# A change to a kernel

A Trainium2 kernel in raw Bass. Each change is traced through the code before it is run; then its result is given, and at the end why.

## The inputs

From the reference program:

~~~python
kernel_name = 'mk_adj_preln_d1_adj_256_a09931'
_drawn_inputs = setup_inputs
def setup_inputs(seed: int = 0):
    np.random.seed(seed)
    _w = jnp.asarray
    def _rec_inputs():
        import jax
        import jax.numpy as jnp
        _gk = jax.random.key(seed)
        x = -0.0006008 + 1.001 * jax.random.normal(jax.random.fold_in(_gk, 1), (8192, 256), jnp.float32)
        _a = jax.random.bernoulli(jax.random.fold_in(_gk, 2), 0.000488281, (8192, 8192))
        adj = _a.astype(jnp.int32)
        return x, adj
    x, adj = _rec_inputs()
    def _L0_gnn_setup():
        import jax, jax.numpy as jnp
        import numpy as np
        N, D_IN, D_OUT = (10000, 256, 256)
        key = jax.random.key(seed)
        k1, k2, k3, k4 = jax.random.split(key, 4)
        def xavier(k, shape, gain=1.414):
            fan_in, fan_out = (shape[0], shape[1])
            bound = gain * np.sqrt(6.0 / (fan_in + fan_out))
            return jax.random.uniform(k, shape, jnp.float32, -bound, bound)
        return {'input': jax.random.normal(k1, (N, D_IN), jnp.float32), 'adj': jax.random.randint(k2, (N, N), 0, 2, jnp.int32), 'M': N, 'W': xavier(k3, (D_IN, D_OUT)), 'b': jnp.zeros((D_OUT,), jnp.float32), 'a': xavier(k4, (D_OUT, 1))}
    _L0_gnn_all = _L0_gnn_setup()
    _L0_gnn_in = {k: v for k, v in _L0_gnn_all.items() if k in ('W', 'b', 'a', )}
    del _L0_gnn_all
    return {
        "x": x,
        "adj": adj,
        "L0_gnn_W": _L0_gnn_in["W"],
        "L0_gnn_b": _L0_gnn_in["b"],
        "L0_gnn_a": _L0_gnn_in["a"],
    }
def setup_inputs(seed=0):
    import zlib
    import numpy as np
    out = dict(_drawn_inputs(seed))
    spreads = {'L0_gnn_b': (0.0, 0.547)}
    factors = {}
    for name, (base, spread) in spreads.items():
        noise = np.random.default_rng([zlib.crc32(name.encode()), seed]).standard_normal(out[name].shape)
        drawn = base * np.exp(spread * noise) if base else spread * noise
        out[name] = jnp.asarray(drawn.astype(out[name].dtype))
    for name, factor in factors.items():
        out[name] = (out[name] * factor).astype(out[name].dtype)
    return out
~~~

## The kernel

This version passes the check below. Parts that the changes do not touch are left out, as marked.

~~~python
import concourse.bass as bass
from concourse import mybir
from contextlib import ExitStack
def gnn_layer(nc: bass.Bass, x: bass.AP, adj: bass.AP, W: bass.AP, b: bass.AP, a: bass.AP, out: bass.AP):
    f32, bf16, i32, u32 = mybir.dt.float32, mybir.dt.bfloat16, mybir.dt.int32, mybir.dt.uint32
    ALU, ACT, AX = mybir.AluOpType, mybir.ActivationFunctionType, mybir.AxisListType
    P = 128
    N, D = x.shape
    T = N // P
    DK = D // P
    HALF = N // 2
    NBLK = 8
    BW = N // NBLK
    BANK = 512
    NB = BW // BANK
    NCH = 4
# ... lines 17 to 23 stand in the diff
    NBATCH = T // BATCH
    QUAD = 4
    LAG = 2 * NBATCH
    GB = 8
    EXPMASK, MANT, EBIAS = 0x7F800000, 23, 127
    table = nc.dram_tensor("table", (N, TW), f32, kind="Internal").ap()
    erow = nc.dram_tensor("erow", (T, P), f32, kind="Internal").ap()
    x_b = x.rearrange("(n i p) d -> n p i d", p=P, i=BATCH)
# ... lines 32 to 36 left out
    with ExitStack() as ctx:
        def sb(name, shape, dt):
            return ctx.enter_context(nc.sbuf_tensor(name, shape, dt))
        def ps(name, shape, dt=f32):
            return ctx.enter_context(nc.psum_tensor(name, shape, dt))
        def sem(name):
            return ctx.enter_context(nc.semaphore(name))
        ident = sb("ident", [P, P], f32)
        shifts = sb("shifts", [P, NBLK, P], bf16)
        ones = sb("ones", [P, P], f32)
        base = sb("base", [P, NCH, 8], f32)
        w_sb = sb("w_sb", [P, DK, D], f32)
        bias = sb("bias", [P, D], f32)
# ... lines 50 to 53 left out
        deg = sb("deg", [P, T], f32)
        found = sb("found", [P, T], f32)
        vals = sb("vals", [P, 2, NF], f32)
        pos = sb("pos", [P, NF], u32)
        expo = sb("expo", [P, 2, NF], i32)
        col = sb("col", [P, NF], f32)
        key = sb("key", [P, 2, NF], f32)
# ... lines 61 to 80 stand in the diff
        var = sb("var", [P, BATCH], f32)
        std = sb("std", [P, BATCH], f32)
        rstd = sb("rstd", [P, BATCH], f32)
        nmr = sb("nmr", [P, BATCH], f32)
        h = sb("h", [P, 2, D], f32)
        hT = sb("hT", [P, 2, D], f32)
        zb = sb("zb", [P, 2, D], f32)
        th = sb("th", [P, 2, D], f32)
        junk = sb("junk", [P, D], f32)
        stage = sb("stage", [P, 2, QUAD, TW], f32)
        hsum = sb("hsum", [P, 2, QUAD], f32)
# ... lines 92 to 98 stand in the diff
        tlist = sb("tlist", [1, T], f32)
        tiles = sb("tiles", [1, T], i32)
        nflag = sb("nflag", [1, 1], f32)
# ... lines 102 to 110 stand in the diff
        x_in = [sem(f"x_in{p}") for p in range(2)]
        var_ready = sem("var_ready")
# ... lines 113 to 116 left out
        hT_ready = [sem(f"hT_ready{p}") for p in range(2)]
        z_psum = [sem(f"z_psum{p}") for p in range(2)]
        z_staged = [sem(f"z_staged{p}") for p in range(2)]
# ... lines 120 to 124 left out
        stage_free = [sem(f"stage_free{p}") for p in range(2)]
        adj_in = [[sem(f"adj_in{p}{i}") for i in range(2)] for p in range(2)]
# ... lines 127 to 141 stand in the diff
        list_ready = sem("list_ready")
        et_psum = sem("et_psum")
# ... lines 144 to 148 left out
        g_table = [sem(f"g_table{p}") for p in range(2)]
        g_nmax = sem("g_nmax")
        g_w = sem("g_w")
# ... lines 152 to 156 left out
        g_out = sem("g_out")
        g_stored = sem("g_stored")
# ... lines 159 to 187 stand in the diff
            return (k, 0) if par == 1 else (k - 1, 1)
        @block.sync
        def _(sp):
            sp.dma_start(w_sb[:, :, :], W.rearrange("(k p) d -> p k d", p=P)).then_inc(params_in, 16)
            sp.dma_start(bias[:, :], b.partition_broadcast(P)).then_inc(params_in, 16)
            sp.dma_start(avec[:, :], a.rearrange("d o -> (o d)").partition_broadcast(P)).then_inc(params_in, 16)
            with sp.Fori(0, T // 2) as k:
                for par in range(2):
                    for i in range(2):
                        sp.wait_ge(adj_free[par][i], free(k))
# ... lines 198 to 202 left out
            with sp.If(count > 0):
                for par in range(2):
                    sp.wait_ge(ot_out[par], 16 * (T // 2))
# ... lines 206 to 208 left out
                sp.sem_inc(g_stored, 1)
                with sp.Fori(0, count) as r:
                    tile = sp.value_load(tiles[0:1, bass.ds(r, 1)], min_val=0, max_val=T - 1)
                    sp.wait_ge(g_stored, free(r))
# ... lines 213 to 219 stand in the diff
                    sp.wait_ge(g_ot, r + 1)
                    sp.dma_start(out[bass.ds(tile * P, P), :], ot[:, 0, :]).then_inc(g_out, 16)
                    sp.wait_ge(g_out, 16 * (r + 1))
                    sp.sem_inc(g_stored, 1)
        @block.gpsimd
        def _(pool):
            for q in range(2):
# ... lines 227 to 243 stand in the diff
                                        channel_multiplier=1).then_inc(consts, 1)
            for n in range(NBATCH):
                for q in range(BATCH // QUAD):
                    g = n * (BATCH // QUAD) + q
                    pool.wait_ge(staged, g + 1)
                    pool.dma_start(table_q[g], stage[:, g % 2, :, :]).then_inc(stored, 16)
                    pool.wait_ge(stored, 16 * (g + 1))
                    pool.sem_inc(stage_free[g % 2], 1)
# ... lines 252 to 271 stand in the diff
        @block.scalar
        def _(act):
# ... lines 274 to 281 stand in the diff
                                         accum_out=halfdeg[:, i, bass.ds(2 * k + par, 1)])\
                      .then_inc(adj_free[par][i], 1)
            def relu(d, bp, hf, j):
# ... lines 285 to 291 stand in the diff
                m, u, q = 4 * (4 * d + 2 * bp + hf) + j // 2, j % 2, j // 4
# ... lines 293 to 299 stand in the diff
                act.wait_ge(dotted[u], free(m))
                nc.scalar.activation(th[:, u, :], zb[:, u, :], ACT.Tanh,
                                     accum_out=hsum[:, q, j % 4:j % 4 + 1]).then_inc(th_ready[u], 1)
            for u in range(2):
                act.sem_inc(h_ready[u], 1)
                act.sem_inc(z_staged[u], 1)
                act.sem_inc(th_ready[u], 1)
            with act.Fori(0, NBATCH // 2) as d:
                for bp in range(2):
# ... lines 309 to 311 left out
                    with act.Fori(0, 2) as hf:
                        relu(d, bp, hf, 0)
                        relu(d, bp, hf, 1)
                        for j in range(8):
                            stage_z(d, bp, hf, j)
                            if j + 2 < 8:
                                relu(d, bp, hf, j + 2)
# ... lines 319 to 346 stand in the diff
            count = act.value_load(ntiles[0:1, 0:1], min_val=0, max_val=T)
# ... lines 348 to 367 stand in the diff
                    for j in range(NBLK // 2):
                        for n in range(NB):
                            last = nc.tensor.matmul(packed[par][n][:, :], shifts[:, i * NBLK // 2 + j, :],
                                                    mask[:, par, i, j * BW + n * BANK:j * BW + (n + 1) * BANK],
                                                    start=(i == 0 and j == 0), stop=(i == 1 and j == NBLK // 2 - 1))
                    last.then_inc(mask_free[par][i], 1)
            def turn(d, bp, hf, j):
                m, u = 4 * (4 * d + 2 * bp + hf) + j // 2, j % 2
                pe.wait_ge(h_ready[u], ready(m))
                pe.wait_ge(hT_ready[u], free(m))
                for c in range(DK):
                    last = nc.tensor.transpose(pT[u][:, c * P:(c + 1) * P], h[:, u, c * P:(c + 1) * P], ident[:, :])
                last.then_inc(hT_psum[u], 1)
            def project(d, bp, hf, j):
                m, u = 4 * (4 * d + 2 * bp + hf) + j // 2, j % 2
# ... lines 383 to 389 stand in the diff
                for bp in range(2):
                    with pe.Fori(0, 2) as hf:
# ... lines 392 to 396 left out
                    pack(2 * d + bp, 0)
# ... lines 398 to 417 stand in the diff
                nc.tensor.transpose(pz[0][0:T, 0:P], escores[:, :], ident[:, :]).then_inc(et_psum, 1)
                with pe.Fori(0, count) as r:
# ... lines 420 to 428 stand in the diff
                        return last
                    pe.wait_ge(g_w, r + 1)
                    for q in range(NQ):
                        if q >= 2:
                            pe.wait_ge(g_wT[q % 2], NQ // 2 * r + q // 2)
                        for c in range(4):
                            last = nc.tensor.transpose(packed[q % 2][0][:, c * P:(c + 1) * P],
                                                       g_w_f[:, (4 * q + c) * P:(4 * q + c + 1) * P], ident[:, :])
                        last.then_inc(g_tr[q % 2], 1)
# ... lines 438 to 441 left out
        def _(dve):
            for par in range(2):
                dve.sem_inc(packed_free[par], 1)
# ... lines 445 to 455 stand in the diff
                chunks = [packed[par][c * CW // BANK][:, c * CW % BANK:c * CW % BANK + CW] for c in range(NCH)]
                for c in range(NCH):
                    v.max(out=vals[:, 0, 8 * c:8 * c + 8], in_=chunks[c])
                v.drain()
                for c in range(NCH):
                    last = v.max_index(out=pos[:, 8 * c:8 * c + 8], in_max=vals[:, 0, 8 * c:8 * c + 8],
                                       in_values=chunks[c])
                last.then_inc(packed_free[par], 1)
                v.tensor_single_scalar(expo[:, 0, :], vals[:, 0, :].bitcast(i32), EXPMASK, op=ALU.bitwise_and)
                v.drain()
                v.tensor_tensor(vals[:, 1, :], vals[:, 0, :], expo[:, 0, :].bitcast(f32), op=ALU.subtract)
                v.tensor_tensor(col[:, :], base[:, :, :].rearrange("p c e -> p (c e)"), pos[:, :], op=ALU.subtract)
                v.drain()
                v.tensor_single_scalar(expo[:, :, :], vals[:, :, :].bitcast(i32), MANT, op=ALU.logical_shift_right)
                v.drain()
                for o in range(2):
                    v.scalar_tensor_tensor(key[:, o, :], in0=expo[:, o, :], scalar=-float(BW), in1=col[:, :],
                                           op0=ALU.mult, op1=ALU.add)
                v.drain()
                v.scalar_tensor_tensor(key2[:, :], in0=vals[:, :, :].rearrange("p o f -> p (o f)"), scalar=0.0,
                                       in1=key[:, :, :].rearrange("p o f -> p (o f)"), op0=ALU.is_gt, op1=ALU.mult)
                v.drain()
                v.max(out=top[:, 0:8], in_=key2[:, :])
                v.drain()
                v.match_replace(out=key2[:, :], in_to_replace=top[:, 0:8], in_values=key2[:, :], imm_value=0.0)
                v.drain()
                v.max(out=top[:, 8:16], in_=key2[:, :])
# ... lines 483 to 496 stand in the diff
                dve.wait_ge(th_ready[u], free(m))
                nc.vector.tensor_tensor(zb[:, u, :], stage[:, q, j % 4, 0:D], bias[:, :],
                                        op=ALU.add).then_inc(zb_ready[u], 1)
            def dot_a(d, bp, hf, j):
                m, u, q = 4 * (4 * d + 2 * bp + hf) + j // 2, j % 2, j // 4
                dve.wait_ge(th_ready[u], ready(m))
                nc.vector.scalar_tensor_tensor(junk[:, :], in0=th[:, u, :], scalar=1.0, in1=avec[:, :],
                                               op0=ALU.mult, op1=ALU.mult,
                                               accum_out=escore[:, q, j % 4:j % 4 + 1]).then_inc(dotted[u], 1)
            def scores(d, bp, hf, q):
                nc.vector.drain()
                nc.vector.tensor_scalar(epen[:, q, :], hsum[:, q, :], 0.0, NEG, op0=ALU.is_equal, op1=ALU.mult)
# ... lines 509 to 515 stand in the diff
                    v = nc.vector
# ... lines 517 to 523 stand in the diff
                    v.tensor_tensor(var[:, :], stats[:, :, 2], stats[:, :, 5], op=ALU.add)
                    v.drain()
                    v.scalar_tensor_tensor(mdif[:, :], in0=mdif[:, :], scalar=0.25, in1=mdif[:, :],
                                           op0=ALU.mult, op1=ALU.mult)
                    v.tensor_scalar(var[:, :], var[:, :], 1.0 / D, EPS, op0=ALU.mult, op1=ALU.add)
                    v.drain()
                    v.tensor_tensor(var[:, :], var[:, :], mdif[:, :], op=ALU.add).then_inc(var_ready, 1)
                    dve.wait_ge(std_ready, 2 * d + bp + 1)
                    v.reciprocal(rstd[:, :], std[:, :])
                    v.drain()
                    v.scalar_tensor_tensor(nmr[:, :], in0=msum[:, :], scalar=-0.5, in1=rstd[:, :],
                                           op0=ALU.mult, op1=ALU.mult).then_inc(rstd_ready, 1)
                    with dve.Fori(0, 2) as hf:
                        copy_hT(d, bp, hf, 0)
                        copy_hT(d, bp, hf, 1)
                        for j in range(8):
# ... lines 540 to 543 left out
                            if j % 4 == 3:
# ... lines 545 to 603 stand in the diff
            v.drain()
            for g in range(T // 8):
                v.max(out=tlist[:, 8 * g:8 * g + 8], in_=tkey[:, :])
                v.drain()
                v.match_replace(out=tkey[:, :], in_to_replace=tlist[:, 8 * g:8 * g + 8], in_values=tkey[:, :],
                                imm_value=0.0)
                v.drain()
            v.tensor_scalar(tiles[:, :], tlist[:, :], -1.0, float(T), op0=ALU.mult, op1=ALU.add)
            v.drain().then_inc(list_ready, 1)
            dve.wait_ge(list_ready, 1)
            count = dve.value_load(ntiles[0:1, 0:1], min_val=0, max_val=T)
            with dve.If(count > 0):
                dve.wait_ge(et_psum, 1)
                v.tensor_copy(eT[:, :], pz[0][0:T, 0:P]).then_inc(et_ready, 1)
                with dve.Fori(0, count) as r:
                    dve.wait_ge(g_adj, 16 * (r + 1))
                    v.tensor_scalar(g_mask_f, g_mask_i, 0.0, NEG, op0=ALU.is_le, op1=ALU.mult)
                    v.drain()
# ... lines 622 to 635 stand in the diff
                            dve.wait_ge(g_mm[q % 2], NQ // 2 * r + q // 2)
# ... lines 637 to 643 stand in the diff
    import numpy as _np
# ... lines 645 to 656 left out
~~~

## The check

Each version is built for the chip and then run in the instruction-level simulator with its race detector on. The run must end, and the outputs must be finite and agree with the reference within bounds. A version can fail by a data race, a semaphore race, a deadlock, NaN or inf, wrong values, a read of memory that it has not written, or a refusal by the build. The simulator fills memory that was never written with NaN and refuses most reads of bytes that still belong to an earlier tile.

## Change 1, to the kernel above

~~~diff
--- before.py
+++ after.py
@@ -17,7 +17,11 @@
     CW = BW // NCH
     NF = NCH * 8
     K = 16
-    TW = D + 1
+    NG = 5
+    CAP = NG * P
+    LW = K + 2
+    TW = D + 2
+    ONE, E = D, D + 1
     NEG = -1e30
     EPS = 1e-5
     BATCH = 16
@@ -61,20 +65,35 @@
         key2 = sb("key2", [P, 2 * NF], f32)
         top = sb("top", [P, K], f32)
         junk16 = sb("junk16", [P, K], f32)
-        keys = sb("keys", [P, T, K], f32)
-        slots = sb("slots", [P, 2, K, TW], f32)
-        idx = sb("idx", [P, 2, K], u32)
-        pen = sb("pen", [P, 2, K], f32)
-        sc = sb("sc", [P, 2, K], f32)
-        rmax = sb("rmax", [P, 2, 1], f32)
-        nmax = sb("nmax", [P, 2, 1], f32)
-        wt = sb("wt", [P, 2, K], f32)
-        den = sb("den", [P, 2, 1], f32)
-        dmax = sb("dmax", [P, 2, 1], f32)
-        rden = sb("rden", [P, 2, 1], f32)
-        diag = sb("diag", [P, 2, K, P], f32)
+        lists = sb("lists", [P, T, LW], f32)
+        upto = sb("upto", [P, P], f32)
+        place = sb("place", [P, CAP], f32)
+        nth = sb("nth", [P, NG, K], f32)
+        number = sb("number", [P, P], f32)
+        ends = sb("ends", [P, 1], f32)
+        begun = sb("begun", [P, CAP], f32)
+        band = sb("band", [P, 2, CAP], f32)
+        which = sb("which", [P, 2, NG, K], f32)
+        edge = sb("edge", [P, NG, K], f32)
+        ekey = sb("ekey", [P, NG], f32)
+        idx = sb("idx", [P, 2, NG], u32)
+        owner = sb("owner", [P, 2, NG], f32)
+        slots = sb("slots", [P, 2, NG, TW], f32)
+        back = sb("back", [P, 2, NG, P], f32)
+        pen = sb("pen", [P, K], f32)
+        which_e = sb("which_e", [P, 2, NG, K], f32)
+        sc = sb("sc", [P, K], f32)
+        rmax = sb("rmax", [P, 1], f32)
+        nmax = sb("nmax", [P, 1], f32)
+        arg = sb("arg", [P, NG], f32)
+        wt = sb("wt", [P, 2, NG], f32)
+        wback = sb("wback", [P, 2, NG, P], f32)
+        dmax = sb("dmax", [P, 1], f32)
+        rden = sb("rden", [P, 1], f32)
         xt = sb("xt", [P, 2, D], f32)
         ot = sb("ot", [P, 2, D], f32)
+        xb = sb("xb", [P, 2, BATCH * D], f32)
+        xrows = xb[:, :, :].rearrange("p b (i d) -> p b i d", d=D)
         stats = sb("stats", [P, BATCH, 6], f32)
         msum = sb("msum", [P, BATCH], f32)
         mdif = sb("mdif", [P, BATCH], f32)
@@ -92,7 +111,9 @@
         escore = sb("escore", [P, 2, QUAD], f32)
         epen = sb("epen", [P, 2, QUAD], f32)
         escores = sb("escores", [P, T], f32)
-        lost = sb("lost", [P, T], f32)
+        lost = sb("lost", [P, 2, T], f32)
+        tover = sb("tover", [1, T], f32)
+        den = sb("den", [P, 1], f32)
         tord = sb("tord", [1, T], f32)
         tflag = sb("tflag", [1, T], f32)
         tkey = sb("tkey", [1, T], f32)
@@ -102,9 +123,13 @@
         ntiles = sb("ntiles", [1, 1], i32)
         eT = sb("eT", [T, P], f32)
         packed = [[ps(f"packed{p}{n}", [P, BANK]) for n in range(NB)] for p in range(2)]
-        pT = [ps(f"pT{p}", [P, D]) for p in range(2)]
-        pz = [ps(f"pz{p}", [P, D]) for p in range(2)]
+        pT = [ps(f"pT{p}", [P, BANK]) for p in range(2)]
+        pz = [ps(f"pz{p}", [P, BANK]) for p in range(2)]
         acc = pT
+        found_at = pz[0][:, 0:NG * LW].rearrange("p (g w) -> p g w", w=LW)
+        es = pz[1][:, 0:K]
+        end = pz[1][:, K:K + 1]
+        nmax_at = pz[1][:, 2 * K:2 * K + NG]
         consts = sem("consts")
         gconst = sem("gconst")
         params_in = sem("params_in")
@@ -127,15 +152,24 @@
         adj_free = [[sem(f"adj_free{p}{i}") for i in range(2)] for p in range(2)]
         mask_free = [[sem(f"mask_free{p}{i}") for i in range(2)] for p in range(2)]
         packed_free = [sem(f"packed_free{p}") for p in range(2)]
-        idx_ready = [sem(f"idx_ready{p}") for p in range(2)]
-        gathering = [sem(f"gathering{p}") for p in range(2)]
+        idx_ready = sem("idx_ready")
+        gathering = sem("gathering")
         gathered = [sem(f"gathered{p}") for p in range(2)]
-        sc_ready = [sem(f"sc_ready{p}") for p in range(2)]
-        wt_ready = [sem(f"wt_ready{p}") for p in range(2)]
-        diag_ready = [sem(f"diag_ready{p}") for p in range(2)]
-        acc_ready = [sem(f"acc_ready{p}") for p in range(2)]
+        back_ready = sem("back_ready")
+        which_e_ready = sem("which_e_ready")
+        es_ready = sem("es_ready")
+        nmax_ready = sem("nmax_ready")
+        nmax_at_ready = sem("nmax_at_ready")
+        arg_ready = sem("arg_ready")
+        wt_ready = sem("wt_ready")
+        wback_ready = sem("wback_ready")
+        acc_ready = sem("acc_ready")
+        band_ready = sem("band_ready")
+        found_at_ready = sem("found_at_ready")
+        end_ready = sem("end_ready")
+        end_used = sem("end_used")
         xt_in = [sem(f"xt_in{p}") for p in range(2)]
-        ot_ready = [sem(f"ot_ready{p}") for p in range(2)]
+        ot_ready = sem("ot_ready")
         ot_out = [sem(f"ot_out{p}") for p in range(2)]
         lost_ready = sem("lost_ready")
         lost_psum = sem("lost_psum")
@@ -159,29 +193,37 @@
         g_mask_i = adj_sb[:, 0, :, :].rearrange("p h c -> p (h c)")
         g_mask_f = g_mask_i.bitcast(f32)
         g_w_f = adj_sb[:, 1, :, :].rearrange("p h c -> p (h c)").bitcast(f32)
-        g_tab = [slots[:, p, 0:GB, :] for p in range(2)]
-        g_wTs = [diag[:, p, 0:4, :].rearrange("p k c -> p (k c)") for p in range(2)]
-        NG = T // GB
+        g_tab = [xb[:, p, 0:GB * TW].rearrange("p (i c) -> p i c", c=TW) for p in range(2)]
+        g_wTs = [wback[:, p, 0:4, :].rearrange("p k c -> p (k c)") for p in range(2)]
+        NL = T // GB
         NQ = T // 4
-        NCONST = 5 + NBLK
+        NCONST = 10 + NBLK
         block = ctx.enter_context(nc.Block())
-        def steps(engine, step):
-            step(0, 0, first=True)
-            step(0, 1)
-            step(1, 0)
-            step(1, 1)
-            with engine.Fori(2, (T - LAG) // 2) as k:
+        def steps(engine, step, scans):
+            full = scans // 2
+            for k in range(2):
+                for par in range(2):
+                    step(k, par, first=(k + par == 0))
+            with engine.Fori(2, full) as k:
                 step(k, 0)
                 step(k, 1)
-            with engine.Fori((T - LAG) // 2, T // 2 - 1) as k:
-                step(k, 0, scan_too=False)
-                step(k, 1, scan_too=False)
-            step(T // 2 - 1, 0, scan_too=False)
-            step(T // 2 - 1, 1, scan_too=False, last=True)
+            if scans % 2:
+                step(full, 0)
+                step(full, 1, scanning=False)
+                full += 1
+            with engine.Fori(full, T // 2 - 1) as k:
+                step(k, 0, scanning=False)
+                step(k, 1, scanning=False)
+            step(T // 2 - 1, 0, scanning=False, ahead=1)
+            step(T // 2 - 1, 1, scanning=False, ahead=0)
         def free(m):
             return m + 1
         def ready(m):
             return m + 2
+        def free2(n):
+            return n + 1
+        def ready2(n):
+            return n + 3
         def after(k, par):
             return (k, 1) if par == 0 else (k + 1, 0)
         def before(k, par):
@@ -213,7 +255,7 @@
                     sp.dma_start(g_mask_i, adj[bass.ds(tile * P, P), :]).then_inc(g_adj, 16)
                     sp.dma_start(g_w_f, erow.rearrange("t p -> (t p)").partition_broadcast(P)).then_inc(g_e, 16)
                     sp.dma_start(xt[:, 0, :], x[bass.ds(tile * P, P), :]).then_inc(g_x, 16)
-                    for g in range(NG):
+                    for g in range(NL):
                         if g >= 2:
                             sp.wait_ge(g_mm[1], NQ // 2 * r + g - 1)
                         sp.dma_start(g_tab[g % 2], table_g[g]).then_inc(g_table[g % 2], 16)
@@ -227,17 +269,28 @@
                 pool.sem_inc(stage_free[q], 1)
             nc.gpsimd.memset(ident[:, :], 0.0).then_inc(gconst, 1)
             nc.gpsimd.memset(shifts[:, :, :], 0.0).then_inc(gconst, 1)
-            nc.gpsimd.memset(slots[:, :, :, D:TW], 0.0).then_inc(consts, 1)
             for par in range(2):
-                pool.dma_start(slots[:, par, :, 0:D], x_b[par]).then_inc(x_in[par], 16)
-            nc.gpsimd.memset(ones[:, :], 1.0).then_inc(consts, 1)
+                pool.dma_start(xrows[:, par, :, :], x_b[par]).then_inc(x_in[par], 16)
+            nc.gpsimd.memset(ones[:, :], 1.0).then_inc(gconst, 1)
+            nc.gpsimd.memset(stage[:, :, :, ONE], 1.0).then_inc(consts, 1)
+            nc.gpsimd.memset(slots[:, :, :, :], 0.0).then_inc(consts, 1)
+            nc.gpsimd.iota(lists[:, :, K + 1], pattern=[[0, T]], base=1, channel_multiplier=1,
+                           allow_small_or_imprecise_dtypes=True).then_inc(consts, 1)
+            nc.gpsimd.iota(place[:, :], pattern=[[1, CAP]], base=0, channel_multiplier=0,
+                           allow_small_or_imprecise_dtypes=True).then_inc(consts, 1)
+            nc.gpsimd.iota(nth[:, :, :], pattern=[[P, NG], [-1, K]], base=0, channel_multiplier=1,
+                           allow_small_or_imprecise_dtypes=True).then_inc(consts, 1)
+            nc.gpsimd.iota(number[:, :], pattern=[[1, P]], base=1, channel_multiplier=0,
+                           allow_small_or_imprecise_dtypes=True).then_inc(consts, 1)
             nc.gpsimd.iota(base[:, :, :], pattern=[[-CW, NCH], [0, 8]], base=N + EBIAS * BW,
                            channel_multiplier=0, allow_small_or_imprecise_dtypes=True).then_inc(consts, 1)
             nc.gpsimd.iota(tord[:, :], pattern=[[-1, T]], base=T, channel_multiplier=0,
                            allow_small_or_imprecise_dtypes=True).then_inc(consts, 1)
-            pool.wait_ge(gconst, 2)
+            pool.wait_ge(gconst, 3)
             nc.gpsimd.affine_select(out=ident[:, :], in_=ident[:, :], compare_op=ALU.not_equal, fill=1.0,
                                     base=0, pattern=[[-1, P]], channel_multiplier=1).then_inc(consts, 1)
+            nc.gpsimd.affine_select(out=upto[:, :], in_=ones[:, :], compare_op=ALU.is_ge, fill=0.0,
+                                    base=0, pattern=[[1, P]], channel_multiplier=-1).then_inc(consts, 1)
             for j in range(NBLK):
                 nc.gpsimd.affine_select(out=shifts[:, j, :], in_=shifts[:, j, :], compare_op=ALU.not_equal,
                                         fill=float(2 ** j), base=0, pattern=[[-1, P]],
@@ -252,20 +305,23 @@
                 if n + 2 < NBATCH:
                     for u in range(2):
                         pool.wait_ge(h_ready[u], ready(BATCH // 2 * (n + 1) - 1))
-                    pool.dma_start(slots[:, n % 2, :, 0:D], x_b[n + 2]).then_inc(x_in[n % 2], 16)
+                    pool.dma_start(xrows[:, n % 2, :, :], x_b[n + 2]).then_inc(x_in[n % 2], 16)
             last_row = pool.alloc_register("last_row")
             pool.reg_mov(last_row, N - 1)
             def gather(k, par):
-                pool.wait_ge(idx_ready[par], k + 1)
-                pool.wait_ge(acc_ready[par], free(k))
-                pool.sem_inc(gathering[par], 1)
-                def fetch(s):
+                n = 2 * k + par
+                pool.wait_ge(idx_ready, n + 1)
+                pool.wait_ge(acc_ready, free2(n))
+                pool.sem_inc(gathering, 1)
+                for g in range(NG):
                     pool.indirect_dma_start(
-                        out=slots[:, par, s, :], out_offset=None, in_=table[:, :],
-                        in_offset=bass.IndirectOffsetOnAxis(ap=idx[:, par, s:s + 1], axis=0),
+                        out=slots[:, par, g, :], out_offset=None, in_=table[:, :],
+                        in_offset=bass.IndirectOffsetOnAxis(ap=idx[:, par, g:g + 1], axis=0),
                         bounds_check=last_row, oob_is_err=False).then_inc(gathered[par], 16)
-                for s in range(K):
-                    fetch(s)
+                for g in range(NG):
+                    last = nc.gpsimd.tensor_scalar(back[:, par, g, :], number[:, :], owner[:, par, g:g + 1], None,
+                                                   op0=ALU.is_equal)
+                last.then_inc(back_ready, 1)
             with pool.Fori(0, T // 2) as k:
                 gather(k, 0)
                 gather(k, 1)
@@ -274,8 +330,8 @@
             for par in range(2):
                 for i in range(2):
                     act.sem_inc(adj_free[par][i], 1)
-            def scan(k, par):
-                for i in range(2):
+            def scan(k, par, halves=(0, 1)):
+                for i in halves:
                     act.wait_ge(adj_in[par][i], 16 * (k + 1))
                     act.wait_ge(mask_free[par][i], free(k))
                     nc.scalar.activation(mask[:, par, i, :], adj_sb[:, par, i, :], ACT.Relu,
@@ -285,7 +341,7 @@
                 m, u = 4 * (4 * d + 2 * bp + hf) + j // 2, j % 2
                 act.wait_ge(hT_psum[u], free(m))
                 i = 8 * hf + j
-                nc.scalar.activation(h[:, u, :], slots[:, bp, bass.ds(i, 1), 0:D].rearrange("p o d -> p (o d)"),
+                nc.scalar.activation(h[:, u, :], xrows[:, bp, bass.ds(i, 1), :].rearrange("p o d -> p (o d)"),
                                      ACT.Relu, scale=rstd[:, bass.ds(i, 1)],
                                      bias=nmr[:, bass.ds(i, 1)]).then_inc(h_ready[u], 1)
             def stage_z(d, bp, hf, j):
@@ -293,7 +349,7 @@
                 act.wait_ge(z_psum[u], ready(m))
                 if j % 4 == 0:
                     act.wait_ge(stage_free[q], free(4 * d + 2 * bp + hf))
-                nc.scalar.copy(stage[:, q, j % 4, 0:D], pz[u][:, :]).then_inc(z_staged[u], 1)
+                nc.scalar.copy(stage[:, q, j % 4, 0:D], pz[u][:, 0:D]).then_inc(z_staged[u], 1)
             def tanh(d, bp, hf, j):
                 m, u, q = 4 * (4 * d + 2 * bp + hf) + j // 2, j % 2, j // 4
                 act.wait_ge(zb_ready[u], ready(m))
@@ -319,28 +375,28 @@
                             tanh(d, bp, hf, j)
                     scan(2 * d + bp, 0)
                     scan(2 * d + bp, 1)
-            def exps(k, par):
-                act.wait_ge(sc_ready[par], k + 1)
-                nc.scalar.activation(wt[:, par, :], sc[:, par, :], ACT.Exp, bias=nmax[:, par, :],
-                                     accum_out=den[:, par, :]).then_inc(wt_ready[par], 1)
             def load_x(k, par):
-                act.wait_ge(ot_ready[par], free(k))
+                act.wait_ge(ot_ready, free2(2 * k + par))
                 act.dma_start(xt[:, par, :], x_t[bass.ds(2 * k + par, 1), :, :].rearrange("o p d -> (o p) d"))\
                    .then_inc(xt_in[par], 16)
             def store(k, par):
-                act.wait_ge(ot_ready[par], ready(k))
+                act.wait_ge(ot_ready, ready2(2 * k + par))
                 act.dma_start(out_t[bass.ds(2 * k + par, 1), :, :].rearrange("o p d -> (o p) d"), ot[:, par, :])\
                    .then_inc(ot_out[par], 16)
-            def step(k, par, first=False, scan_too=True, last=False):
-                load_x(k, par)
-                if scan_too:
-                    scan(k + LAG // 2, par)
-                exps(k, par)
+            def step(k, par, first=False, scanning=True, ahead=2):
+                if scanning:
+                    scan(k + LAG // 2 + 1, par, [0])
+                act.wait_ge(arg_ready, 2 * k + par + 1)
+                nc.scalar.activation(wt[:, par, :], arg[:, :], ACT.Exp).then_inc(wt_ready, 1)
+                if scanning:
+                    scan(k + LAG // 2 + 1, par, [1])
                 if not first:
                     store(*before(k, par))
-                if last:
-                    store(k, par)
-            steps(act, step)
+                load_x(k, par)
+            scan(LAG // 2, 0)
+            scan(LAG // 2, 1)
+            steps(act, step, T - LAG - 2)
+            store(T // 2 - 1, 1)
             for par in range(2):
                 act.wait_ge(ot_out[par], 16 * (T // 2))
             act.wait_ge(list_ready, 1)
@@ -348,20 +404,20 @@
             with act.If(count > 0):
                 with act.Fori(0, count) as r:
                     act.wait_ge(g_nmax, r + 1)
-                    nc.scalar.activation(g_w_f, g_w_f, ACT.Exp, bias=nmax[:, 0, :],
-                                         accum_out=den[:, 0, :]).then_inc(g_w, 1)
+                    nc.scalar.activation(g_w_f, g_w_f, ACT.Exp, bias=nmax[:, :],
+                                         accum_out=den[:, :]).then_inc(g_w, 1)
         @block.tensor
         def _(pe):
             for par in range(2):
                 pe.sem_inc(hT_psum[par], 1)
                 pe.sem_inc(z_psum[par], 1)
-                pe.sem_inc(acc_ready[par], 1)
+                pe.sem_inc(acc_ready, 1)
                 for i in range(2):
                     pe.sem_inc(mask_free[par][i], 1)
             pe.wait_ge(consts, NCONST)
             pe.wait_ge(params_in, 48)
-            def pack(k, par):
-                for i in range(2):
+            def pack(k, par, halves=(0, 1)):
+                for i in halves:
                     pe.wait_ge(adj_free[par][i], ready(k))
                     if i == 0:
                         pe.wait_ge(packed_free[par], free(k))
@@ -383,7 +439,7 @@
                 pe.wait_ge(hT_ready[u], ready(m))
                 pe.wait_ge(z_staged[u], free(m))
                 for c in range(DK):
-                    last = nc.tensor.matmul(pz[u][:, :], hT[:, u, c * P:(c + 1) * P], w_sb[:, c, :],
+                    last = nc.tensor.matmul(pz[u][:, 0:D], hT[:, u, c * P:(c + 1) * P], w_sb[:, c, :],
                                             start=(c == 0), stop=(c == DK - 1))
                 last.then_inc(z_psum[u], 1)
             with pe.Fori(0, NBATCH // 2) as d:
@@ -398,20 +454,59 @@
                     pack(2 * d + bp, 1)
             for u in range(2):
                 pe.wait_ge(z_staged[u], ready(T // 2 - 1))
-            def sum_slots(k, par):
-                pe.wait_ge(diag_ready[par], k + 1)
-                pe.wait_ge(ot_ready[par], free(k))
-                for s in range(K):
-                    last = nc.tensor.matmul(acc[par][:, :], diag[:, par, s, :], slots[:, par, s, 0:D],
-                                            start=(s == 0), stop=(s == K - 1))
-                last.then_inc(acc_ready[par], 1)
-            def step(k, par, first=False, scan_too=True, last=False):
-                if scan_too:
-                    pack(k + LAG // 2, par)
-                sum_slots(k, par)
-            steps(pe, step)
+            def prefix(k, par):
+                n = 2 * k + par
+                nc.tensor.matmul(end, upto[:, :], found[:, bass.ds(n, 1)], start=True, stop=True).then_inc(end_ready, 1)
+            def look_up(k, par):
+                n = 2 * k + par
+                pe.wait_ge(band_ready, n + 1)
+                for g in range(NG):
+                    last = nc.tensor.matmul(found_at[:, g, :], band[:, par, g * P:(g + 1) * P],
+                                            lists[:, bass.ds(n, 1), :].rearrange("p o w -> p (o w)"),
+                                            start=True, stop=True)
+                last.then_inc(found_at_ready, 1)
+            def scores_back(k, par):
+                n = 2 * k + par
+                pe.wait_ge(back_ready, n + 1)
+                pe.wait_ge(which_e_ready, n + 1)
+                for g in range(NG):
+                    last = nc.tensor.matmul(es, back[:, par, g, :], which_e[:, par, g, :],
+                                            start=(g == 0), stop=(g == NG - 1))
+                last.then_inc(es_ready, 1)
+            def max_out(k, par):
+                pe.wait_ge(nmax_ready, 2 * k + par + 1)
+                for g in range(NG):
+                    last = nc.tensor.matmul(nmax_at[:, g:g + 1], band[:, par, g * P:(g + 1) * P], nmax[:, :],
+                                            start=True, stop=True)
+                last.then_inc(nmax_at_ready, 1)
+            def sum_edges(k, par):
+                n = 2 * k + par
+                pe.wait_ge(wback_ready, n + 1)
+                pe.wait_ge(ot_ready, free2(n))
+                for g in range(NG):
+                    last = nc.tensor.matmul(acc[par][:, 0:D + 1], wback[:, par, g, :], slots[:, par, g, 0:D + 1],
+                                            start=(g == 0), stop=(g == NG - 1))
+                last.then_inc(acc_ready, 1)
+            def step(k, par, first=False, scanning=True, ahead=2):
+                scores_back(k, par)
+                if ahead == 2:
+                    prefix(k + 1, par)
+                if scanning:
+                    pack(*after(k + LAG // 2, par), [0])
+                max_out(k, par)
+                if scanning:
+                    pack(*after(k + LAG // 2, par), [1])
+                sum_edges(k, par)
+                if ahead == 2:
+                    look_up(k + 1, par)
+            pack(LAG // 2, 0)
+            for par in range(2):
+                prefix(0, par)
+                look_up(0, par)
+            steps(pe, step, T - LAG - 1)
             pe.wait_ge(lost_ready, 1)
-            nc.tensor.matmul(pT[0][:, 0:T], ones[:, :], lost[:, :], start=True, stop=True).then_inc(lost_psum, 1)
+            nc.tensor.matmul(pT[0][:, 0:2 * T], ones[:, :], lost[:, :, :].rearrange("p a t -> p (a t)"),
+                             start=True, stop=True).then_inc(lost_psum, 1)
             pe.wait_ge(list_ready, 1)
             count = pe.value_load(ntiles[0:1, 0:1], min_val=0, max_val=T)
             with pe.If(count > 0):
@@ -420,9 +515,9 @@
                     def products(q):
                         pe.wait_ge(g_wT[q % 2], NQ // 2 * r + q // 2 + 1)
                         g = q // 2
-                        pe.wait_ge(g_table[g % 2], 16 * (NG // 2 * r + g // 2 + 1))
+                        pe.wait_ge(g_table[g % 2], 16 * (NL // 2 * r + g // 2 + 1))
                         for c in range(4):
-                            last = nc.tensor.matmul(acc[0][:, :], g_wTs[q % 2][:, c * P:(c + 1) * P],
+                            last = nc.tensor.matmul(acc[0][:, 0:D], g_wTs[q % 2][:, c * P:(c + 1) * P],
                                                     g_tab[g % 2][:, 4 * (q % 2) + c, 0:D],
                                                     start=(q == 0 and c == 0), stop=(q == NQ - 1 and c == 3))
                         last.then_inc(g_mm[q % 2], 1)
@@ -445,11 +540,11 @@
                 dve.sem_inc(hT_ready[par], 1)
                 dve.sem_inc(zb_ready[par], 1)
                 dve.sem_inc(dotted[par], 1)
-                dve.sem_inc(ot_ready[par], 1)
+                dve.sem_inc(ot_ready, 1)
             dve.wait_ge(consts, NCONST)
             dve.wait_ge(params_in, 48)
+            v = nc.vector
             def scan(k, par):
-                v = nc.vector
                 dve.wait_ge(mask_free[par][1], ready(k))
                 v.tensor_tensor(deg[:, bass.ds(2 * k + par, 1)], halfdeg[:, 0, bass.ds(2 * k + par, 1)],
                                 halfdeg[:, 1, bass.ds(2 * k + par, 1)], op=ALU.add)
@@ -483,14 +578,14 @@
                 v.drain()
                 v.tensor_scalar(junk16[:, :], top[:, :], 0.0, None, op0=ALU.is_gt, op1=ALU.add,
                                 accum_out=found[:, bass.ds(2 * k + par, 1)])
-                v.tensor_scalar(keys[:, bass.ds(2 * k + par, 1), :].rearrange("p o s -> p (o s)"), top[:, :],
+                v.tensor_scalar(lists[:, bass.ds(2 * k + par, 1), 0:K].rearrange("p o s -> p (o s)"), top[:, :],
                                 1.0, None, op0=ALU.mult)
                 v.drain()
             def copy_hT(d, bp, hf, j):
                 m, u = 4 * (4 * d + 2 * bp + hf) + j // 2, j % 2
                 dve.wait_ge(hT_psum[u], ready(m))
                 dve.wait_ge(z_psum[u], free(m))
-                nc.vector.tensor_copy(hT[:, u, :], pT[u][:, :]).then_inc(hT_ready[u], 1)
+                nc.vector.tensor_copy(hT[:, u, :], pT[u][:, 0:D]).then_inc(hT_ready[u], 1)
             def add_bias(d, bp, hf, j):
                 m, u, q = 4 * (4 * d + 2 * bp + hf) + j // 2, j % 2, j // 4
                 dve.wait_ge(z_staged[u], ready(m))
@@ -509,7 +604,7 @@
                 nc.vector.drain()
                 g = 2 * (4 * d + 2 * bp + hf) + q
                 nc.vector.tensor_tensor(escores[:, bass.ds(QUAD * g, QUAD)], escore[:, q, :], epen[:, q, :], op=ALU.add)
-                nc.vector.tensor_tensor(stage[:, q, :, D], escore[:, q, :], epen[:, q, :],
+                nc.vector.tensor_tensor(stage[:, q, :, E], escore[:, q, :], epen[:, q, :],
                                         op=ALU.add).then_inc(staged, 1)
             with dve.Fori(0, NBATCH // 2) as d:
                 for bp in range(2):
@@ -517,7 +612,7 @@
                     with dve.Fori(0, BATCH) as i:
                         dve.wait_ge(x_in[bp], 16 * (d + 1))
                         v.bn_stats(out=stats[:, bass.ds(i, 1), :].rearrange("p o s -> p (o s)"),
-                                   in_=slots[:, bp, bass.ds(i, 1), 0:D].rearrange("p o d -> p (o d)"))
+                                   in_=xrows[:, bp, bass.ds(i, 1), :].rearrange("p o d -> p (o d)"))
                     v.drain()
                     v.tensor_tensor(msum[:, :], stats[:, :, 1], stats[:, :, 4], op=ALU.add)
                     v.tensor_tensor(mdif[:, :], stats[:, :, 1], stats[:, :, 4], op=ALU.subtract)
@@ -545,59 +640,101 @@
                                 scores(d, bp, hf, j // 4)
                     scan(2 * d + bp, 0)
                     scan(2 * d + bp, 1)
-            def issue(k, par):
-                n = 2 * k + par
-                nc.vector.tensor_scalar(idx[:, par, :], keys[:, bass.ds(n, 1), :].rearrange("p o s -> p (o s)"),
-                                        -1.0, float(N), op0=ALU.mult, op1=ALU.add).then_inc(idx_ready[par], 1)
-                nc.vector.tensor_scalar(pen[:, par, :], keys[:, bass.ds(n, 1), :].rearrange("p o s -> p (o s)"),
-                                        0.0, NEG, op0=ALU.is_equal, op1=ALU.mult)
-            def score(k, par):
-                v = nc.vector
-                dve.wait_ge(gathered[par], 16 * K * (k + 1))
-                v.tensor_tensor(sc[:, par, :], slots[:, par, :, D], pen[:, par, :], op=ALU.add)
-                v.drain()
-                v.tensor_reduce(rmax[:, par, :], sc[:, par, :], axis=AX.X, op=ALU.max)
-                v.drain()
-                v.tensor_scalar(nmax[:, par, :], rmax[:, par, :], -1.0, -NEG / 10, op0=ALU.mult, op1=ALU.min)\
-                 .then_inc(sc_ready[par], 1)
-            def spread(k, par):
-                v = nc.vector
-                dve.wait_ge(wt_ready[par], k + 1)
-                v.tensor_tensor(diag[:, par, :, :], ident[:, :].unsqueeze(1).broadcast_to([P, K, P]),
-                                wt[:, par, :].unsqueeze(2).broadcast_to([P, K, P]), op=ALU.mult)\
-                 .then_inc(diag_ready[par], 1)
-                v.tensor_scalar(dmax[:, par, :], den[:, par, :], 1e-30, None, op0=ALU.max)
-                v.drain()
-                v.reciprocal(rden[:, par, :], dmax[:, par, :])
-                v.drain()
+            v = nc.vector
+            def select(k, par):
+                dve.wait_ge(found_at_ready, 2 * k + par + 1)
+                v.tensor_tensor(which[:, par, :, :], nth[:, :, :],
+                                found_at[:, :, K:K + 1].broadcast_to([P, NG, K]), op=ALU.is_equal)
+                v.tensor_copy(owner[:, par, :], found_at[:, :, K + 1])
+                v.drain()
+                v.tensor_tensor(edge[:, :, :], which[:, par, :, :], found_at[:, :, 0:K], op=ALU.mult)
+                v.drain()
+                v.tensor_reduce(ekey[:, :], edge[:, :, :], axis=AX.X, op=ALU.add)
+                v.drain()
+                v.tensor_scalar(idx[:, par, :], ekey[:, :], -1.0, float(N), op0=ALU.mult, op1=ALU.add)\
+                 .then_inc(idx_ready, 1)
+            def score_edges(k, par):
+                n = 2 * k + par
+                dve.wait_ge(gathered[par], 16 * NG * (k + 1))
+                v.tensor_tensor(which_e[:, par, :, :], which[:, par, :, :],
+                                slots[:, par, :, E:E + 1].broadcast_to([P, NG, K]), op=ALU.mult)\
+                 .then_inc(which_e_ready, 1)
+                v.tensor_scalar(pen[:, :], lists[:, bass.ds(n, 1), 0:K].rearrange("p o s -> p (o s)"),
+                                0.0, NEG, op0=ALU.is_equal, op1=ALU.mult)
+            def bounds(k, par):
+                n = 2 * k + par
+                dve.wait_ge(end_ready, n + 1)
+                v.tensor_tensor(lists[:, bass.ds(n, 1), K], end, found[:, bass.ds(n, 1)], op=ALU.subtract)
+                v.tensor_copy(ends[:, :], end)
+            def row_max(k, par):
+                dve.wait_ge(es_ready, 2 * k + par + 1)
+                v.tensor_tensor(sc[:, :], es, pen[:, :], op=ALU.add)
+                v.drain()
+                v.tensor_reduce(rmax[:, :], sc[:, :], axis=AX.X, op=ALU.max)
+                v.drain()
+                v.tensor_scalar(nmax[:, :], rmax[:, :], -1.0, -NEG / 10, op0=ALU.mult, op1=ALU.min)\
+                 .then_inc(nmax_ready, 1)
+            def less_max(k, par):
+                dve.wait_ge(nmax_at_ready, 2 * k + par + 1)
+                v.tensor_tensor(arg[:, :], slots[:, par, :, E], nmax_at, op=ALU.add)
+                v.drain()
+                v.tensor_scalar(arg[:, :], arg[:, :], 1.0, None, op0=ALU.min).then_inc(arg_ready, 1)
+            def lay_out(k, par):
+                n = 2 * k + par
+                v.drain()
+                v.tensor_scalar(begun[:, :], place[:, :], lists[:, bass.ds(n, 1), K], None, op0=ALU.is_ge)
+                v.drain()
+                v.scalar_tensor_tensor(band[:, par, :], in0=place[:, :], scalar=ends[:, :], in1=begun[:, :],
+                                       op0=ALU.is_lt, op1=ALU.mult).then_inc(band_ready, 1)
+            def weigh(k, par):
+                dve.wait_ge(wt_ready, 2 * k + par + 1)
+                v.tensor_tensor(wback[:, par, :, :], back[:, par, :, :],
+                                wt[:, par, :].unsqueeze(2).broadcast_to([P, NG, P]), op=ALU.mult)\
+                 .then_inc(wback_ready, 1)
             def finish(k, par):
-                dve.wait_ge(acc_ready[par], ready(k))
+                n = 2 * k + par
+                dve.wait_ge(acc_ready, ready2(n))
+                v.tensor_scalar(dmax[:, :], acc[par][:, D:D + 1], 1e-30, None, op0=ALU.max)
+                v.drain()
+                v.reciprocal(rden[:, :], dmax[:, :])
+                v.drain()
                 dve.wait_ge(xt_in[par], 16 * (k + 1))
                 if not (isinstance(k, int) and k == 0):
                     dve.wait_ge(ot_out[par], 16 * k)
-                nc.vector.scalar_tensor_tensor(ot[:, par, :], in0=acc[par][:, :], scalar=rden[:, par, :],
-                                               in1=xt[:, par, :], op0=ALU.mult, op1=ALU.add)\
-                  .then_inc(ot_ready[par], 1)
-            def step(k, par, first=False, scan_too=True, last=False):
-                if first:
-                    issue(k, par)
-                if not last:
-                    issue(*after(k, par))
-                if scan_too:
+                v.scalar_tensor_tensor(ot[:, par, :], in0=acc[par][:, 0:D], scalar=rden[:, :],
+                                       in1=xt[:, par, :], op0=ALU.mult, op1=ALU.add).then_inc(ot_ready, 1)
+            def step(k, par, first=False, scanning=True, ahead=2):
+                if ahead >= 1:
+                    select(*after(k, par))
+                score_edges(k, par)
+                if scanning:
                     scan(k + LAG // 2, par)
-                score(k, par)
+                if ahead == 2:
+                    bounds(k + 1, par)
+                row_max(k, par)
                 if not first:
                     finish(*before(k, par))
-                spread(k, par)
-                if last:
-                    finish(k, par)
-            steps(dve, step)
-            v = nc.vector
+                less_max(k, par)
+                if ahead == 2:
+                    lay_out(k + 1, par)
+                weigh(k, par)
+            for par in range(2):
+                bounds(0, par)
+                lay_out(0, par)
+                if par == 0:
+                    select(0, 0)
+            steps(dve, step, T - LAG)
+            finish(T // 2 - 1, 1)
             v.drain()
-            v.tensor_tensor(lost[:, :], deg[:, :], found[:, :], op=ALU.subtract).then_inc(lost_ready, 1)
+            v.tensor_copy(lost[:, 1, :], found[:, :])
+            v.tensor_tensor(lost[:, 0, :], deg[:, :], found[:, :], op=ALU.subtract).then_inc(lost_ready, 1)
             dve.wait_ge(lost_psum, 1)
-            v.tensor_scalar(tflag[:, :], pT[0][0:1, 0:T], 0.0, None, op0=ALU.is_gt, op1=ALU.add,
-                            accum_out=nflag[:, :])
+            v.tensor_scalar(tover[:, :], pT[0][0:1, T:2 * T], float(CAP), None, op0=ALU.is_gt)
+            v.drain()
+            v.scalar_tensor_tensor(tflag[:, :], in0=pT[0][0:1, 0:T], scalar=0.0, in1=tover[:, :],
+                                   op0=ALU.is_gt, op1=ALU.max)
+            v.drain()
+            v.tensor_reduce(nflag[:, :], tflag[:, :], axis=AX.X, op=ALU.add)
             v.drain()
             v.tensor_tensor(tkey[:, :], tflag[:, :], tord[:, :], op=ALU.mult)
             v.tensor_copy(ntiles[:, :], nflag[:, :])
@@ -622,14 +759,14 @@
                     dve.wait_ge(g_e, 16 * (r + 1))
                     v.tensor_tensor(g_w_f, g_w_f, g_mask_f, op=ALU.add)
                     v.drain()
-                    v.tensor_reduce(rmax[:, 0, :], g_w_f, axis=AX.X, op=ALU.max)
+                    v.tensor_reduce(rmax[:, :], g_w_f, axis=AX.X, op=ALU.max)
                     v.drain()
-                    v.tensor_scalar(nmax[:, 0, :], rmax[:, 0, :], -1.0, -NEG / 10, op0=ALU.mult, op1=ALU.min)\
+                    v.tensor_scalar(nmax[:, :], rmax[:, :], -1.0, -NEG / 10, op0=ALU.mult, op1=ALU.min)\
                      .then_inc(g_nmax, 1)
                     dve.wait_ge(g_w, r + 1)
-                    v.tensor_scalar(dmax[:, 0, :], den[:, 0, :], 1e-30, None, op0=ALU.max)
+                    v.tensor_scalar(dmax[:, :], den[:, :], 1e-30, None, op0=ALU.max)
                     v.drain()
-                    v.reciprocal(rden[:, 0, :], dmax[:, 0, :])
+                    v.reciprocal(rden[:, :], dmax[:, :])
                     for q in range(NQ):
                         dve.wait_ge(g_tr[q % 2], NQ // 2 * r + q // 2 + 1)
                         if q >= 2:
@@ -637,7 +774,7 @@
                         v.tensor_copy(g_wTs[q % 2], packed[q % 2][0][:, :]).then_inc(g_wT[q % 2], 1)
                     dve.wait_ge(g_mm[1], NQ // 2 * (r + 1))
                     dve.wait_ge(g_x, 16 * (r + 1))
-                    v.scalar_tensor_tensor(ot[:, 0, :], in0=acc[0][:, :], scalar=rden[:, 0, :], in1=xt[:, 0, :],
+                    v.scalar_tensor_tensor(ot[:, 0, :], in0=acc[0][:, 0:D], scalar=rden[:, :], in1=xt[:, 0, :],
                                            op0=ALU.mult, op1=ALU.add).then_inc(g_ot, 1)
 _INS = ['x', 'adj', 'L0_gnn_W', 'L0_gnn_b', 'L0_gnn_a']
 def kernel(**inputs):
~~~

### Trace

1. Hunks, in order.
- Constants: `NG = 5`, `CAP` 640, `LW` 18, `TW` 258, `ONE, E` = 256, 257.
- SBUF: `keys`, `diag` and the old `slots` go; `lists`, `band`, `which`, `back`, `wback`, `xb` and others arrive; `pen`, `sc`, `nmax` lose their parity axis.
- `lost` gets two planes; `tover` and a single `den` are added.
- PSUM: `pT`, `pz` become whole banks; `found_at` is in `pz[0]`; `es`, `end`, `nmax_at` share `pz[1]`.
- Semaphores: many become one per kernel.
- Aliases `g_tab`, `g_wTs`; `NCONST`; `steps`; `free2`/`ready2`.
- Pool: new constants, `xrows` loads, 5 gathers and `back`.
- ACT: `scan` by halves, exp of `arg`, later store and load.
- PE: `prefix`, `look_up`, `scores_back`, `max_out`, `sum_edges`.
- DVE: `select` through `finish`, new tail; fallback renames.

2. Space. The replaced group, with the unchanged `xt` and `ot`, now takes 75,524 bytes per partition, 32,768 of them `xb` and 10,320 `slots`. `adj_sb` is about 65,536 by its views, and `mask` about 32,768 if bf16 (its declaration is left out). Remaining visible tensors add about 31,000. The sum is near 204,800 against about 212,800 usable, so it fits. PSUM is 4 + 2 + 2 = 8 banks. `g_tab` needs 8 × 258 = 2064 of 4096 elements.

3. Constants. Increments of `consts`: stage memset, slots memset, six iotas, `ident`, `upto` = 10, plus 8 shifts; `NCONST` is 18. `upto` reads `ones`, covered by `pool.wait_ge(gconst, 3)`. `number` is read on Pool after `idx_ready`, which DVE increments only after `consts`. Closed.

4. Arithmetic. `upto[p,j]` is 1 for p ≤ j, so `end` is an inclusive count; subtracting `found` gives the start. `nth` is place − s, and equality with the start picks s = place − start. A place past the total has no band: `found_at` is 0, owner 0, `ekey` 0, idx 8192, skipped by the bounds check. Its slot keeps zero or old finite data and `back` is 0. `arg` is clamped at 1, so exp stays finite. An empty row has `es` 0 and `pen` −1e30, sum 0, giving `x`. Mean edges per tile are 512 against 640; an excess is flagged through `tover`. The values hold.

5. Trip counts. ACT scans tiles 8 and 9, then 54 steps scan n + 10. PE packs tile 8, then 55 steps pack n + 9: Fori 2..26, an odd half at k = 27, then 28..30. DVE scans n + 8 for 56 steps. All end at tile 63. `prefix(k + 1)` runs up to k = 30, so tile 63 is the last. The counts agree.

6. Shared counters. `acc_ready` starts at 2. `gather` n waits n + 1, meaning tile n − 2 is summed; `finish` n waits n + 3. `ot_ready` follows the same scheme. One engine increments each in order. `gathered[par]` takes 80 per tile, and DVE waits 80(k + 1); the next gather on that parity waits on `acc_ready`, which follows that DVE wait. No two increments can meet one wait.

7. Could a step deadlock? For step n: DVE selects n + 1, from PE `look_up(n + 1)` at the end of PE step n − 1; `which_e` releases `scores_back(n)`, then `prefix(n + 2)`; DVE `bounds` and `row_max` release `max_out`; `finish(n − 1)` needs `sum_edges(n − 1)`, already issued; `less_max` releases ACT, then `weigh`, then `sum_edges(n)`. ACT's scan of n + 10 needs PE's pack of n + 8, in PE step n − 1. No cycle. The prologue alternates prefix, band, look-up in matching order.

8. Does `prefix` write `pz[1]` while DVE reads `es` there? The Trainium skill's PSUM page says different engines in one bank and quadrant collide. `bounds` waits `end_ready` for tile n + 2 before `row_max` reads `es`, so the write is over. `max_out` waits `nmax_ready`, after both reads. The next `scores_back` waits `which_e_ready` n + 2, after `less_max`. For `pz[0]`, `look_up(n + 2)` waits `band_ready` n + 3, incremented after `select(n + 1)`. Closed.

9. Buffer reuse across engines. `band[par]` is rewritten by `lay_out(n + 2)` after `nmax_at_ready` n + 1. `arg` is rewritten after `wt_ready`, waited in `weigh`. `wback[par]` is rewritten after `finish(n − 1)`. `owner` and `idx` for n + 2 are rewritten in step n + 1, after the PE wait on `back_ready` and the DVE wait on `gathered` for n. `found` is scanned tiles ahead of `prefix`. All ordered.

10. Same-engine reads on DVE. `select` drains between its dependent operations, and `lay_out` opens with `v.drain()` for `lists` and `ends`. `finish` drains before using `rden`. `which` is written a step before `score_edges` reads it, with drains between.

11. Is `pen` drained? `score_edges` writes `which_e` with `.then_inc(which_e_ready, 1)` and after it `v.tensor_scalar(pen[:, :], ...)`, with no increment. `row_max` reads it: `v.tensor_tensor(sc[:, :], es, pen[:, :], op=ALU.add)`. At n = 0 or 30, `scan` lies between and ends in `v.drain()`. At n = 56 (k = 28, par 0) `scanning=False` removes it. What remains is `bounds`: a wait on `end_ready`, a `tensor_tensor` and a `tensor_copy`, no drain.

12. Could the wait on `es_ready` supply the order? PE increments it after `which_e_ready`, hence after the instruction in front of the `pen` write. It says nothing of the later `pen`. `end_ready` likewise comes from PE after `scores_back`. DVE increments no semaphore between the `pen` write and the `sc` read. At n = 62 and 63, where `ahead` is 1 and 0, `bounds` is gone too, and the read is the very next DVE instruction after a wait. The Trainium skill's Vector engine page warns that the pipeline flush does not make a same-engine read-after-write safe without a semaphore; an intervening operation helped in measurement, but at n = 62 and 63 there is none.

13. Did the old code have this gap? `issue` wrote `pen` for the following tile, and `score` read it one step later, past drains in `score` and `spread`. The move into `score_edges` with one undivided buffer removed that separation. The gap is new.

14. Tail. `lost` planes are written before `lost_ready`; `tover`, `tflag`, `nflag` are drained between. The undrained `rden` in the fallback is covered by the later `g_wT` increments and the `g_mm` wait.

15. Weighing: values, counts, bank order and capacity hold. The one fault is the `pen` read after write, unordered in all eight non-scanning steps of every run and first met at n = 56. The forecast is a reported data race on `pen`; the remaining doubt is whether the detector credits DVE's own order.

Verdict before the run: it fails with a data race (chance of passing: 24 in 100).

### Result

The version failed with a data race.

~~~text
RaceCondition: Single-core race (core 0)
READ(pen) without proper synchronization with prior op WRITE(pen) which is DVE instruction #2817, but this READ is only synchronized with DVE instructions through #2816.
Prior Instruction I-3304 : DVE TensorScalarPtr out=[dt.float32@pen_set:[[16, 128], [1, 16]]] in=[dt.float32@lists_set:R[DVE_tmp_3309][[1152, 128], [1, 16]], 0, -1000000000000000000000000000000] op0=AluOpType.is_equal reverse0=False op1=AluOpType.mult reverse1=False apply_transpose=False is_tensor_scalar_addr=False is_scalar_tensor_tensor=False is_tensor_tensor_scan=False negate_second_output=False 
Current Instruction I-3333 : DVE TensorTensor wait:S[es_ready]>=R[DVE_tmp_3330] out=[dt.float32@sc_set:[[16, 128], [1, 16]]] in=[dt.float32@pz1_set:[[512, 128], [1, 16]], dt.float32@pen_set:[[16, 128], [1, 16]]] op=AluOpType.add 
~~~

## Trying a fix

Step 11 found this fault. The READ is `row_max`, I-3333; the unsynchronized WRITE is the `pen` penalty of `score_edges`, I-3304, DVE #2817. The wait on `es_ready` orders DVE only through #2816, the `which_e` write ahead of it, as step 12 argued.

~~~diff
--- before.py
+++ after.py
@@ -657,9 +657,9 @@
                 n = 2 * k + par
                 dve.wait_ge(gathered[par], 16 * NG * (k + 1))
+                v.tensor_scalar(pen[:, :], lists[:, bass.ds(n, 1), 0:K].rearrange("p o s -> p (o s)"),
+                                0.0, NEG, op0=ALU.is_equal, op1=ALU.mult)
                 v.tensor_tensor(which_e[:, par, :, :], which[:, par, :, :],
                                 slots[:, par, :, E:E + 1].broadcast_to([P, NG, K]), op=ALU.mult)\
                  .then_inc(which_e_ready, 1)
-                v.tensor_scalar(pen[:, :], lists[:, bass.ds(n, 1), 0:K].rearrange("p o s -> p (o s)"),
-                                0.0, NEG, op0=ALU.is_equal, op1=ALU.mult)
             def bounds(k, par):
                 n = 2 * k + par
~~~

With `pen` written before `which_e`, the chain `which_e_ready`, `scores_back`, `es_ready` covers both writes, also at n = 62 and 63. The previous `row_max` read of `pen` lies before its drains, so rewriting is safe. No count, buffer or wait changes. The run stopped at the first non-scanning step, so a later fault in the last steps or the tail could still be hidden; none shows in the printed lines. Chance of passing: 88 in 100.

The patched version passed the check.

The run confirms that the reorder removes the reported race and that no further fault shows through the last steps and the tail; it was not run on a chip. The patch cures the fault: `es_ready` now covers the `pen` write. It gives up having `which_e` issued ahead of `pen`, so PE's release comes one DVE instruction later in program order. A `v.drain()` at the head of `row_max` would be another place to mend.

## Why change 1 failed

The rule is in the message: a wait orders a DVE read only after those DVE instructions that its semaphore chain covers. The Vector engine page agrees that the per-instruction flush does not make a same-engine read-after-write safe.

In the earlier kernel `issue` wrote `pen[:, par, :]` a step ahead, and the drains in `score` and `spread` came before its read; only tile 0's was written in its own step, ahead of the drains in `scan`.

Harm on a chip is unclear and not run: the page measured stale reads between consecutive operations, but one intervening operation removed them, and in the last two steps a cross-engine wait stands between.

The trace in hindsight. Steps 11 and 12 decided it. Step 13 leaves out tile 0, whose old `pen` write and read shared a step with the drains of `scan` between. Step 2 rested on the left-out `mask` and `adj_sb` declarations, and the patched version settles that the space fits. Step 15's doubt about the detector crediting DVE's own order is settled: it does not. The run of the patched version shows no second fault.

To carry over. When a write is moved closer to a read of the same buffer on the same engine, check on every variant of the step that a drain stands between them, or that the reader waits on a semaphore chain that starts at that write or at a later compute instruction of the engine. Include the variants where skipped work took its drains away.
